# A change to a kernel

A Trainium2 kernel in Tile. Each change is traced through the code before it is run; then its result is given, and at the end why.

## The kernel

This version passes the check below.

~~~python
import math
from contextlib import ExitStack
import numpy as np
import concourse.bass as bass
import concourse.tile as tile
from concourse import mybir
from concourse._compat import with_exitstack
F32 = mybir.dt.float32
F32R = mybir.dt.float32r
F16 = mybir.dt.float16
BF16 = mybir.dt.bfloat16
I32 = mybir.dt.int32
AF = mybir.ActivationFunctionType
ALU = mybir.AluOpType
AX = mybir.AxisListType
PSUM = bass.MemoryType.PSUM
DRAM = bass.MemoryType.DRAM
P = 128
T = 512
D = 512
DG = 1024
NJ = 4
NC = 4
EPSILON = 0.001
BCOEF = float(np.exp(np.float32(-EPSILON)))
ADEC = -math.expm1(-EPSILON)
@with_exitstack
def block_kernel(
    ctx: ExitStack,
    tc: tile.TileContext,
    x: bass.AP,
    xT: bass.AP,
    cx: bass.AP,
    mask: bass.AP,
    winT: bass.AP,
    brow: bass.AP,
    ginit: bass.AP,
    wrT: bass.AP,
    wkT: bass.AP,
    wvT: bass.AP,
    cols_d: bass.AP,
    consts_d: bass.AP,
    tri_d: bass.AP,
    out: bass.AP,
):
    nc = tc.nc
    NB = x.shape[0]
    cpool = ctx.enter_context(tc.tile_pool(name="cpool", bufs=1))
    wpool = ctx.enter_context(tc.tile_pool(name="wpool", bufs=1))
    xpool = ctx.enter_context(tc.tile_pool(name="xpool", bufs=3))
    rpool = ctx.enter_context(tc.tile_pool(name="rpool", bufs=2))
    apool = ctx.enter_context(tc.tile_pool(name="apool", bufs=4))
    gpool = ctx.enter_context(tc.tile_pool(name="gpool", bufs=5))
    hpool = ctx.enter_context(tc.tile_pool(name="hpool", bufs=4))
    tpool = ctx.enter_context(tc.tile_pool(name="tpool", bufs=2))
    spool = ctx.enter_context(tc.tile_pool(name="spool", bufs=3))
    dpool = ctx.enter_context(tc.tile_pool(name="dpool", bufs=3, space=DRAM))
    ps_mm = ctx.enter_context(tc.tile_pool(name="ps_mm", bufs=3, space=PSUM))
    ps_tr = ctx.enter_context(tc.tile_pool(name="ps_tr", bufs=4, space=PSUM))
    ps_c = ctx.enter_context(tc.tile_pool(name="ps_c", bufs=1, space=PSUM))
    x_of, raw_of, xh_of, mv_of, rs_of, s_of, cx_of, sq_of = ({} for _ in range(8))
    pc_of, pa_of, pk_of, pr_of, pw_of, tr_of, pm_of = ({} for _ in range(7))
    r2_of, y_of, pv_of, m_of, kr_of, ka_of, sg_of = ({} for _ in range(7))
    def load_raw(b):
        raw_of[b] = []
        for h in range(2):
            t = rpool.tile([P, 2, T], F32, tag="raw", name=f"raw{b}_{h}")
            nc.sync.dma_start(
                t, xT[b].rearrange("(p cc) t -> p cc t", cc=NC)[:, 2 * h : 2 * h + 2]
            )
            raw_of[b].append(t)
    def load_x(b):
        t = xpool.tile([P, NJ, D], F32, tag="x", name=f"x{b}")
        nc.sync.dma_start(t, x[b].rearrange("(p j) d -> p j d", j=NJ))
        x_of[b] = t
    def load_ctx(b, j):
        t = gpool.tile([P, DG], F32, tag="cx", name=f"cx{b}_{j}")
        nc.sync.dma_start(t, cx[b].rearrange("(p j) d -> p j d", j=NJ)[:, j])
        cx_of[(b, j)] = t
    tri = cpool.tile([P, P], F16, name="tri")
    ones = cpool.tile([P, P], F16, name="ones")
    consts = cpool.tile([P, 3, P], F32, name="consts")
    iota, scan_m, ident = consts[:, 0], consts[:, 1], consts[:, 2]
    b_bc = cpool.tile([P, D], F32, name="b_bc")
    g_bc = cpool.tile([P, D], F32, name="g_bc")
    cols = cpool.tile([P, 3, NC], F32, name="cols")
    g_c, mu = cols[:, 0], cols[:, 1:3]
    om = cpool.tile([P, 2, NC], F32, name="om")
    msk = cpool.tile([P, NC, NB], I32, name="msk")
    mhalf = cpool.tile([P, NJ], F32, name="mhalf")
    plug = cpool.tile([P, NB, NJ], I32, name="plug")
    wh, wl, wstage = {}, {}, {}
    def load_w(nm, src, tag):
        wstage[nm] = []
        for h in range(2):
            t = hpool.tile([P, 2, D], F32, tag=tag, name=f"ws{nm}{h}")
            for g in range(2):
                nc.sync.dma_start(t[:, g], src[:, 2 * h + g])
            wstage[nm] += [t[:, 0], t[:, 1]]
        wh[nm] = wpool.tile([P, NC, D], F32R, name=f"wh{nm}")
        wl[nm] = wpool.tile([P, NC, D], F32R, name=f"wl{nm}")
    def split_w(nm, c, eng):
        src = wstage[nm][c]
        nc.scalar.copy(wh[nm][:, c], src)
        eng.tensor_tensor(wl[nm][:, c], src, wh[nm][:, c].bitcast(F32), ALU.subtract)
    def prep_wa_mean():
        gm = tpool.tile([P, NC, P], F32, tag="pv", name="gm")
        nc.vector.tensor_scalar(
            gm, g_c.unsqueeze(2).broadcast_to([P, NC, P]), 1.0 / D, None, ALU.mult
        )
        pm = ps_mm.tile([P, D], F32, tag="mm", name="pm")
        for c in range(NC):
            nc.tensor.matmul(
                pm, gm[:, c], wstage["a"][c], start=(c == 0), stop=(c == NC - 1)
            )
        pm_of["a"] = pm
    def prep_wa(c):
        w = wstage["a"][c]
        nc.vector.scalar_tensor_tensor(
            w, w, g_c[:, c : c + 1], pm_of["a"], ALU.mult, ALU.subtract
        )
        split_w("a", c, nc.vector)
    hj = cpool.tile([P, 2, NC, NB], F32, name="hj")
    ohj = cpool.tile([P, NC, NB, NJ], F16, name="ohj")
    lh_of = []
    def limbs():
        lm = tpool.tile([P, NC, 3, NB], I32, tag="pv", name="lm")
        nc.vector.tensor_scalar(lm[:, :, 0], msk, 2047, None, ALU.bitwise_and)
        nc.vector.tensor_scalar(
            lm[:, :, 1], msk, 11, 2047, ALU.arith_shift_right, ALU.bitwise_and
        )
        nc.vector.tensor_scalar(lm[:, :, 2], msk, 22, None, ALU.arith_shift_right)
        lh = tpool.tile([P, NC, 3, NB], F16, tag="kr", name="lh")
        nc.vector.tensor_copy(lh, lm)
        lh_of.append(lh)
    def boundaries():
        lh = lh_of.pop()
        pc = ps_tr.tile([P, NC, 3, NB], F32, tag="tr", name="pcum")
        for c in range(NC):
            for k in range(c + 1):
                nc.tensor.matmul(
                    pc[:, c], tri if k == c else ones, lh[:, k], start=(k == 0), stop=(k == c)
                )
        cum = tpool.tile([P, 3, NC, NB], I32, tag="kr", name="cum")
        for w in range(3):
            nc.vector.tensor_copy(cum[:, w], pc[:, :, w])
        for w, sh in ((1, 11), (2, 22)):
            nc.vector.tensor_scalar(cum[:, w], cum[:, w], sh, None, ALU.logical_shift_left)
        neg = tpool.tile([P, NC, NB], I32, tag="sg", name="neg")
        v = cum[:, 0]
        nc.vector.memset(neg, -1)
        for t in (cum[:, 1], cum[:, 2], msk, neg):
            nc.gpsimd.tensor_tensor(v, v, t, ALU.add)
        nc.vector.tensor_scalar(neg, v, 31, T, ALU.arith_shift_right, ALU.bitwise_and)
        nc.gpsimd.tensor_tensor(v, v, neg, ALU.add)
        nc.vector.tensor_scalar(cum[:, 1], v, 2, None, ALU.arith_shift_right)
        nc.vector.tensor_scalar(cum[:, 2], v, 3, None, ALU.bitwise_and)
        nc.vector.tensor_copy(hj, cum[:, 1:3])
        nc.vector.tensor_tensor(
            ohj,
            hj[:, 1].unsqueeze(3).broadcast_to([P, NC, NB, NJ]),
            iota[:, 0:NJ].unsqueeze(1).unsqueeze(1).broadcast_to([P, NC, NB, NJ]),
            ALU.is_equal,
        )
    def make_plug(b0, n):
        cp = ps_c.tile([P, n * (NJ + 1)], F32, tag="c", name=f"cp{b0}")
        cnt = cp[:, : n * NJ].rearrange("p (b j) -> p b j", j=NJ)
        pb = cp[:, n * NJ :]
        for b in range(b0, b0 + n):
            ohp = tpool.tile([P, NC, P], F16, tag="pv", name=f"ohp{b}")
            nc.vector.tensor_tensor(
                ohp,
                hj[:, 0, :, b].unsqueeze(2).broadcast_to([P, NC, P]),
                iota.unsqueeze(1).broadcast_to([P, NC, P]),
                ALU.is_equal,
            )
            for c in range(NC):
                nc.tensor.matmul(
                    cnt[:, b - b0], ohp[:, c], ohj[:, c, b], start=(c == 0), stop=(c == NC - 1)
                )
        bm = spool.tile([P, n, NJ], F16, tag="bm", name=f"bm{b0}", bufs=1)
        nc.vector.tensor_scalar(bm, cnt, 1.0, None, ALU.min)
        for j in range(1, NJ):
            nc.vector.tensor_tensor(bm[:, :, j], bm[:, :, j], bm[:, :, j - 1], ALU.add)
        nc.tensor.matmul(pb, tri, bm[:, :, NJ - 1], start=True, stop=True)
        pf = spool.tile([P, n, NJ], F32, tag="pf", name=f"pf{b0}", bufs=1)
        nc.vector.tensor_tensor(pf, bm, pb.unsqueeze(2).broadcast_to([P, n, NJ]), ALU.add)
        nc.vector.tensor_scalar(pf, pf, -1.0, 0.0, ALU.add, ALU.max)
        nc.vector.tensor_copy(plug[:, b0 : b0 + n], pf)
    def x_hi(b, c, tag="xh"):
        pool = apool if tag == "xh" else hpool
        t = pool.tile([P, 2, T], F32R, tag=tag, name=f"xh{b}_{c}")
        nc.scalar.copy(t[:, 0], raw_of[b][c // 2][:, c % 2])
        xh_of[b, c] = t
    def x_lo(b, c, eng):
        t = xh_of[b, c]
        eng.tensor_tensor(
            t[:, 1], raw_of[b][c // 2][:, c % 2], t[:, 0].bitcast(F32), ALU.subtract
        )
    def stat1(b, j):
        if j == 0:
            mv_of[b] = (
                spool.tile([P, NJ, 6], F32, tag="st", name=f"st{b}"),
                spool.tile([P, NJ, 2], F32, tag="mv", name=f"mv{b}"),
            )
        st, mv = mv_of[b]
        nc.vector.bn_stats(st[:, j], x_of[b][:, j])
        nc.vector.bn_aggr(mv[:, j], st[:, j])
    def stat1_end(b):
        _, mv = mv_of.pop(b)
        rs = spool.tile([P, NJ], F32, tag="rs", name=f"rs{b}")
        nc.vector.tensor_scalar(rs, mv[:, :, 1], 1.0 + 1e-5, 1e-10, ALU.mult, ALU.add)
        nc.gpsimd.tensor_tensor(rs, rs, mhalf, ALU.pow)
        rs_of[b] = rs
        nc.gpsimd.dma_start(
            x_of[b], b_bc.unsqueeze(1).broadcast_to([P, NJ, D]), accum_op=ALU.add
        )
    def sq(b, j):
        if j == 0:
            sq_of[b] = spool.tile([P, NJ], F32, tag="sq", name=f"sq{b}")
        jk = tpool.tile([P, DG], BF16, tag="junk", name=f"jk{b}_{j}", bufs=1)
        nc.scalar.activation(jk, cx_of[b, j], AF.Square, accum_out=sq_of[b][:, j : j + 1])
    def sq_end(b):
        nc.vector.tensor_scalar(sq_of[b], sq_of[b], 1.0 / DG, 1e-5, ALU.mult, ALU.add)
        nc.gpsimd.tensor_tensor(sq_of[b], sq_of[b], mhalf, ALU.pow)
    def scan_u(b, j):
        u = cx_of[b, j][:, :D]
        nc.vector.scalar_tensor_tensor(
            u, u, sq_of[b][:, j : j + 1], g_bc, ALU.mult, ALU.mult
        )
        if j:
            nc.vector.scalar_tensor_tensor(
                u, cx_of[b, j - 1][:, :D], ADEC, u, ALU.mult, ALU.add
            )
    def scan_mm(b):
        pc = ps_c.tile([P, D], F32, tag="c", name=f"pc{b}")
        nc.tensor.matmul(pc, scan_m, cx_of[b, NJ - 1][:, :D], start=True, stop=True)
        pc_of[b] = pc
        s_of[b] = dpool.tile([T, D], F32, tag="dr", name=f"dr{b}")
    def scan_s(b, j):
        u = cx_of[b, j][:, :D]
        nc.vector.scalar_tensor_tensor(u, pc_of[b], ADEC ** (j + 1), u, ALU.mult, ALU.add)
        nc.sync.dma_start(s_of[b].rearrange("(p j) d -> p j d", j=NJ)[:, j], u)
    def mm3(ps, lh, rh):
        n = 0
        for q, w in ((0, 0), (1, 0), (0, 1)):
            for c in range(NC):
                nc.tensor.matmul(
                    ps, lh(c, q, w), rh(c, q, w), start=(n == 0), stop=(n == 3 * NC - 1)
                )
                n += 1
    W2 = lambda nm, w: (wh, wl)[w][nm]
    def a_mm(b, j, pool=None):
        pool, tag = pool or (ps_mm, "mm")
        ps = pool.tile([P, D], F32, tag=tag, name=f"pa{b}_{j}")
        sl = slice(j * P, (j + 1) * P)
        mm3(ps, lambda c, q, w: xh_of[b, c][:, q, sl], lambda c, q, w: W2("a", w)[:, c])
        pa_of[b, j] = ps
    def a_end(b, j):
        xt = x_of[b][:, j]
        nc.vector.scalar_tensor_tensor(
            xt, pa_of.pop((b, j)), rs_of[b][:, j : j + 1], xt, ALU.mult, ALU.add
        )
    def gather(b, j):
        nc.gpsimd.indirect_dma_start(
            out=x_of[b][:, j],
            out_offset=None,
            in_=s_of[b],
            in_offset=bass.IndirectOffsetOnAxis(ap=plug[:, b, j : j + 1], axis=0),
            compute_op=ALU.add,
        )
    def stat2(b, j):
        st = spool.tile([P, 6], F32, tag="st2", name=f"st2{b}_{j}", bufs=4)
        mv = spool.tile([P, 2], F32, tag="mv2", name=f"mv2{b}_{j}", bufs=4)
        r = spool.tile([P, 2], F32, tag="r2", name=f"r2{b}_{j}", bufs=4)
        nc.vector.bn_stats(st, x_of[b][:, j])
        nc.vector.bn_aggr(mv, st)
        nc.vector.tensor_scalar(r[:, 0:1], mv[:, 1:2], 1e-5, None, ALU.add)
        nc.gpsimd.tensor_tensor(r[:, 0:1], r[:, 0:1], mhalf[:, 0:1], ALU.pow)
        r2_of[b, j] = (mv, r)
    def norm2(b, j):
        mv, r = r2_of.pop((b, j))
        nc.vector.scalar_tensor_tensor(
            r[:, 1:2], mv[:, 0:1], -1.0, r[:, 0:1], ALU.mult, ALU.mult
        )
        y = tpool.tile([P, D], F32, tag="y", name=f"y{b}_{j}")
        nc.scalar.activation(
            y, x_of[b][:, j], AF.Identity, scale=r[:, 0:1], bias=r[:, 1:2]
        )
        y_of[b, j] = y
    def transp(b, j):
        if j == 0:
            tr_of[b] = [
                ps_tr.tile([P, T], F32, tag="tr", name=f"tr{b}_{c}") for c in range(NC)
            ]
        y = y_of.pop((b, j))
        for c in range(NC):
            nc.tensor.transpose(
                tr_of[b][c][:, j * P : (j + 1) * P], y[:, c * P : (c + 1) * P], ident
            )
    def mix_prev(b, w, c):
        pt, o = tr_of[b][c], om[:, w, c : c + 1]
        pv = tpool.tile([P, T], F32, tag="pv", name=f"pv{b}_{w}_{c}")
        nc.vector.memset(pv[:, 0:1], 0.0)
        nc.scalar.activation(pv[:, P:], pt[:, : T - P], AF.Copy, scale=o)
        nc.scalar.activation(pv[:, 1:P], pt[:, T - P : T - 1], AF.Copy, scale=o)
        pv_of[b, w, c] = pv
    def mix(b, w, c):
        pv = pv_of[b, w, c]
        nc.vector.scalar_tensor_tensor(
            pv, tr_of[b][c], mu[:, w, c : c + 1], pv, ALU.mult, ALU.add
        )
        t = hpool.tile([P, 2, T], F32R, tag=f"m{w}", name=f"m{b}_{w}_{c}")
        nc.scalar.copy(t[:, 0], pv)
        m_of[b, w, c] = t
    def mix_lo(b, w, c):
        t = m_of[b, w, c]
        nc.vector.tensor_tensor(
            t[:, 1], pv_of.pop((b, w, c)), t[:, 0].bitcast(F32), ALU.subtract
        )
    def k_mm(b, d):
        ps = ps_mm.tile([P, T], F32, tag="mm", name=f"pk{b}_{d}")
        sl = slice(d * P, (d + 1) * P)
        mm3(ps, lambda c, q, w: W2("k", w)[:, c, sl], lambda c, q, w: m_of[b, 1, c][:, q])
        pk_of[b, d] = ps
    def k_relu(b, d):
        kr = tpool.tile([P, T], F32, tag="kr", name=f"kr{b}_{d}")
        nc.scalar.activation(kr, pk_of[b, d], AF.Relu)
        kr_of[b, d] = kr
    def k_sq(b, d):
        kr = kr_of[b, d]
        nc.vector.scalar_tensor_tensor(kr, pk_of.pop((b, d)), 0.0, kr, ALU.max, ALU.mult)
        t = hpool.tile([P, 2, T], F32R, tag="ka", name=f"ka{b}_{d}")
        nc.scalar.copy(t[:, 0], kr)
        ka_of[b, d] = t
    def k_lo(b, d, eng):
        t = ka_of[b, d]
        eng.tensor_tensor(t[:, 1], kr_of.pop((b, d)), t[:, 0].bitcast(F32), ALU.subtract)
    def r_mm(b, j):
        ps = ps_mm.tile([P, D], F32, tag="mm", name=f"pr{b}_{j}")
        sl = slice(j * P, (j + 1) * P)
        mm3(ps, lambda c, q, w: m_of[b, 0, c][:, q, sl], lambda c, q, w: W2("r", w)[:, c])
        pr_of[b, j] = ps
    def r_sig(b, j):
        sg = tpool.tile([P, D], F32, tag="sg", name=f"sg{b}_{j}")
        nc.scalar.activation(sg, pr_of.pop((b, j)), AF.Sigmoid)
        sg_of[b, j] = sg
    def v_mm(b, j):
        ps = ps_mm.tile([P, D], F32, tag="mm", name=f"pw{b}_{j}")
        sl = slice(j * P, (j + 1) * P)
        mm3(ps, lambda c, q, w: ka_of[b, c][:, q, sl], lambda c, q, w: W2("v", w)[:, c])
        pw_of[b, j] = ps
    def v_end(b, j):
        sg = sg_of.pop((b, j))
        nc.vector.tensor_tensor(sg, pw_of.pop((b, j)), sg, ALU.mult)
        nc.gpsimd.tensor_tensor(x_of[b][:, j], x_of[b][:, j], sg, ALU.add)
    def store(b, j0, j1):
        nc.sync.dma_start(
            out[b].rearrange("(p j) d -> p j d", j=NJ)[:, j0:j1], x_of[b][:, j0:j1]
        )
    DVE, POOL = nc.vector, nc.gpsimd
    nc.vector.memset(mhalf, -0.5)
    nc.vector.memset(ones, 1.0)
    warm = spool.tile([P, NJ], F32, tag="sq", name="warm")
    nc.scalar.activation(warm, mhalf, AF.Sigmoid)
    wsrc = {
        "a": winT.rearrange("(p cc) e -> p cc e", cc=NC),
        "k": wkT.rearrange("(cc p) e -> p cc e", p=P),
        "r": wrT.rearrange("(cc p) e -> p cc e", p=P),
        "v": wvT.rearrange("(cc p) e -> p cc e", p=P),
    }
    NA = min(3, NB)
    nc.scalar.dma_start(cols, cols_d)
    load_w("a", wsrc["a"], "ka")
    nc.scalar.dma_start(msk, mask)
    nc.scalar.dma_start(tri, tri_d)
    load_raw(0)
    for j in range(NJ):
        load_ctx(0, j)
    nc.scalar.dma_start(consts, consts_d)
    nc.scalar.dma_start(g_bc, ginit[0:D].partition_broadcast(P))
    load_x(0)
    nc.scalar.dma_start(b_bc, brow.partition_broadcast(P))
    if NA > 1:
        load_raw(1)
        load_x(1)
    load_w("k", wsrc["k"], "ka")
    if NA > 2:
        load_x(2)
    limbs()
    prep_wa_mean()
    x_hi(0, 0)
    x_hi(0, 1)
    x_lo(0, 0, POOL)
    x_lo(0, 1, POOL)
    for c in range(NC):
        prep_wa(c)
        if c < 2:
            x_hi(0, c + 2)
            x_lo(0, c + 2, POOL)
    for j in range(NJ):
        a_mm(0, j, (ps_tr, "tr"))
    boundaries()
    make_plug(0, 1)
    nc.vector.tensor_scalar(om, mu, -1.0, 1.0, ALU.mult, ALU.add)
    nc.vector.tensor_scalar(g_bc, g_bc, BCOEF, None, ALU.mult)
    for j in range(NJ):
        sq(0, j)
    sq_end(0)
    for j in range(NJ):
        scan_u(0, j)
    scan_mm(0)
    if NA > 1:
        for c in range(NC):
            x_hi(1, c, "m1")
            x_lo(1, c, POOL)
    for j in range(NJ):
        stat1(0, j)
    stat1_end(0)
    for j in range(NJ):
        scan_s(0, j)
    if NA > 2:
        load_raw(2)
    load_w("r", wsrc["r"], "ka")
    if NA > 1:
        for j in range(NJ):
            a_mm(1, j)
            if j == 1:
                for q in range(NJ):
                    a_end(0, q)
                    gather(0, q)
            if j == 2:
                for q in range(NJ):
                    stat1(1, q)
                stat1_end(1)
                a_end(1, 0)
                a_end(1, 1)
        for j in (2, 3):
            a_end(1, j)
    else:
        for q in range(NJ):
            a_end(0, q)
            gather(0, q)
    if NA > 2:
        for c in range(NC):
            x_hi(2, c)
            x_lo(2, c, POOL)
    for c in range(NC):
        split_w("k", c, POOL)
    for j in range(NJ):
        stat2(0, j)
    for j in range(NJ):
        norm2(0, j)
        transp(0, j)
        if NA > 2:
            a_mm(2, j)
            if j == 0:
                for q in range(NJ):
                    stat1(2, q)
                stat1_end(2)
            else:
                a_end(2, j - 1)
    load_w("v", wsrc["v"], "ka")
    for j in range(NJ):
        if NB > 1:
            load_ctx(1, j)
    if NB > 3:
        load_raw(3)
    mix_prev(0, 1, 0)
    for c in range(NC):
        mix(0, 1, c)
        if c + 1 < NC:
            mix_prev(0, 1, c + 1)
        mix_lo(0, 1, c)
    if NA > 2:
        a_end(2, 3)
    for nm in "rv":
        for c in range(NC):
            split_w(nm, c, POOL)
    if NB > 1:
        make_plug(1, NB - 1)
    for i in range(NB):
        n1, n2, n3 = i + 1 < NB, i + 2 < NB, i + 3 < NB
        xa = n1 and i >= 2
        ka_eng = POOL if i < 2 else DVE
        for s in range(16):
            if s < 4:
                k_mm(i, s)
            elif s < 8:
                if xa:
                    a_mm(i + 1, s - 4)
            elif s % 2 == 0:
                r_mm(i, (s - 8) // 2)
            else:
                v_mm(i, (s - 8) // 2)
            if s == 0:
                if i:
                    v_end(i - 1, 3)
                    store(i - 1, 2, 4)
                    if n2:
                        load_x(i + 2)
                mix_prev(i, 0, 0)
                mix(i, 0, 0)
                mix_lo(i, 0, 0)
            if 1 <= s <= 4:
                k_relu(i, s - 1)
                if s < 4:
                    mix_prev(i, 0, s)
                k_sq(i, s - 1)
                if s < 4:
                    mix(i, 0, s)
                k_lo(i, s - 1, ka_eng)
                if s < 4:
                    mix_lo(i, 0, s)
            if n1 and i < 2:
                b = i + 1
                if s == 0:
                    for j in range(NJ):
                        sq(b, j)
                    sq_end(b)
                if 1 <= s <= 4:
                    scan_u(b, s - 1)
                if s == 4:
                    scan_mm(b)
                    for j in range(NJ):
                        scan_s(b, j)
                        if i + 2 < NB:
                            load_ctx(i + 2, j)
                    for j in range(NJ):
                        gather(b, j)
            if n2 and i:
                b = i + 2
                d = 8 if i == 1 else 0
                if d <= s < d + 4:
                    sq(b, s - d)
                    if s == d + 3:
                        sq_end(b)
                d = 11 if i == 1 else 4
                if d <= s < d + 4:
                    scan_u(b, s - d)
                    if s == d + 3:
                        scan_mm(b)
                if i == 1 and s == 15:
                    for j in range(NJ):
                        scan_s(b, j)
                        if n3:
                            load_ctx(i + 3, j)
                if i > 1 and 8 <= s < 12:
                    scan_s(b, s - 8)
                    if n3:
                        load_ctx(i + 3, s - 8)
            if xa and 5 <= s <= 8:
                a_end(i + 1, s - 5)
                gather(i + 1, s - 5)
            if n1 and 7 <= s <= 10:
                stat2(i + 1, s - 7)
            if n1 and 8 <= s <= 11:
                norm2(i + 1, s - 8)
                if s % 2:
                    transp(i + 1, s - 9)
                    transp(i + 1, s - 8)
            if n2 and i and 9 <= s <= 12:
                x_hi(i + 2, s - 9)
                x_lo(i + 2, s - 9, DVE)
                if s == 12 and n3:
                    load_raw(i + 3)
            if s >= 9:
                if s % 2:
                    r_sig(i, (s - 9) // 2)
                else:
                    v_end(i, (s - 10) // 2)
            if s == 13:
                store(i, 0, 2)
            if n1 and 12 <= s <= 15:
                mix_prev(i + 1, 1, s - 12)
                mix(i + 1, 1, s - 12)
                mix_lo(i + 1, 1, s - 12)
            if i and n2 and s >= 12:
                stat1(i + 2, s - 12)
                if s == 15:
                    stat1_end(i + 2)
    v_end(NB - 1, 3)
    store(NB - 1, 2, 4)
def prepare(inputs):
    A = {k: np.asarray(v) for k, v in inputs.items()}
    x = A["x"]
    NB = x.shape[0]
    c32 = np.ascontiguousarray
    q = np.arange(P)
    dlt = q[None, :] - q[:, None] - 1
    with np.errstate(under="ignore"):
        sc = np.where(dlt >= 0, np.exp(math.log(ADEC) * 4.0 * np.maximum(dlt, 0)), 0.0)
    return {
        "x": c32(x),
        "xT": c32(x.reshape(NB, P, NJ, D).transpose(0, 3, 2, 1)).reshape(NB, D, T),
        "cx": c32(A["ctx_2048"]),
        "mask": c32(A["mask_BxS2_if0"].reshape(NB, NC, P).transpose(2, 1, 0)),
        "winT": c32(A["L0_xattn_W_in"].T),
        "brow": c32(A["L0_xattn_b_in"]),
        "ginit": c32(A["L0_xattn_g_init"]),
        "wrT": c32(A["L0_ffn_W_r"].T),
        "wkT": c32(A["L0_ffn_W_k"].T),
        "wvT": c32(A["L0_ffn_W_v"].T),
        "cols_d": c32(
            np.stack(
                [
                    A["L0_xattn_g_res"].reshape(P, NC),
                    A["L0_ffn_mu_r"].reshape(NC, P).T,
                    A["L0_ffn_mu_k"].reshape(NC, P).T,
                ],
                axis=1,
            )
        ),
        "consts_d": np.stack(
            [np.tile(q.astype(np.float32), (P, 1)), sc.astype(np.float32), np.eye(P, dtype=np.float32)],
            axis=1,
        ),
        "tri_d": (q[:, None] < q[None, :]).astype(np.float16),
    }
def kernel(**inputs):
    import concourse.bacc as bacc
    from concourse.bass_utils import run_bass_kernel_spmd
    arrays = prepare(inputs)
    nc = bacc.Bacc("TRN2", target_bir_lowering=False, num_devices=1)
    args = {
        k: nc.dram_tensor(k, v.shape, mybir.dt.from_np(v.dtype), kind="ExternalInput").ap()
        for k, v in arrays.items()
    }
    o = nc.dram_tensor("out", arrays["x"].shape, F32, kind="ExternalOutput").ap()
    with tile.TileContext(nc) as tc:
        block_kernel(tc, **args, out=o)
    r = run_bass_kernel_spmd(nc, [arrays], core_ids=[0])
    return r.results[0]["out"]
~~~

## The check

Each version is built for the chip and then run in the instruction-level simulator with its race detector on. The run must end, and the outputs must be finite and agree with the reference within bounds. A version can fail by a data race, a semaphore race, a deadlock, NaN or inf, wrong values, a read of memory that it has not written, or a refusal by the build. The simulator fills memory that was never written with NaN and refuses most reads of bytes that still belong to an earlier tile. Tile gives a tile its slot at its first write; tiles of one tag take their slots in the order in which the code first writes them, while other ready work may be reordered; a deadlock over slots is found when the kernel is built.

## Change 1, to the kernel above

~~~diff
--- before.py
+++ after.py
@@ -16,6 +16,7 @@
 PSUM = bass.MemoryType.PSUM
 DRAM = bass.MemoryType.DRAM
 P = 128
+ENGINES = ("tensor", "vector", "scalar", "gpsimd", "sync")
 T = 512
 D = 512
 DG = 1024
@@ -24,6 +25,18 @@
 EPSILON = 0.001
 BCOEF = float(np.exp(np.float32(-EPSILON)))
 ADEC = -math.expm1(-EPSILON)
+class InOrder:
+    def __init__(self, tc):
+        for name in ENGINES:
+            setattr(self, name, InOrderEngine(tc, getattr(tc.nc, name)))
+class InOrderEngine:
+    def __init__(self, tc, engine):
+        self._tc, self._engine = tc, engine
+    def __getattr__(self, name):
+        op = getattr(self._engine, name)
+        def issue(*args, **kwargs):
+            return self._tc.keep_in_program_order(op(*args, **kwargs))
+        return issue
 @with_exitstack
 def block_kernel(
     ctx: ExitStack,
@@ -43,7 +56,7 @@
     tri_d: bass.AP,
     out: bass.AP,
 ):
-    nc = tc.nc
+    nc = InOrder(tc)
     NB = x.shape[0]
     cpool = ctx.enter_context(tc.tile_pool(name="cpool", bufs=1))
     wpool = ctx.enter_context(tc.tile_pool(name="wpool", bufs=1))
~~~

### Trace

1. The diff, hunk by hunk.
   - Hunk 1 adds the tuple `ENGINES = ("tensor", "vector", "scalar", "gpsimd", "sync")`.
   - Hunk 2 adds `InOrder` and `InOrderEngine`. Each engine method is wrapped so that its result goes through `self._tc.keep_in_program_order(...)`.
   - Hunk 3 replaces `nc = tc.nc` by `nc = InOrder(tc)` in `block_kernel`. No shape, tag, `bufs` or index changes. Every compute instruction and DMA issue is touched.

2. Are the wrappers sound as Python? `setattr(self, name, InOrderEngine(tc, getattr(tc.nc, name)))` creates the five attributes. The kernel uses `nc.tensor`, `nc.vector`, `nc.scalar`, `nc.gpsimd` and `nc.sync`, and nothing else of `nc`. `_tc` and `_engine` are ordinary instance attributes, so `__getattr__` is not entered for them. `DVE, POOL = nc.vector, nc.gpsimd` yields wrapped engines, so `eng.tensor_tensor` is wrapped as well. The operands pass through `*args, **kwargs` unchanged. No caller in the kernel uses a returned instruction. This closes.

3. What does the ordering mean? The body of `keep_in_program_order` is not printed. Its name, and the per-engine wrapper, say that the instructions of one engine stay in the order in which the code writes them. Before the change ready work could move past blocked work. The question is therefore whether any first write waits for a slot whose last reader stands later in the program, and whether that reader is now behind the wait.

4. First candidate: `rpool` has `bufs=2` for tag `raw`, and `load_raw(0)` makes two tiles. `load_raw(1)` needs both slots back, but the readers `x_hi(0, c)` and `x_lo(0, c, POOL)` are written later.
   - The blocked instruction is a DMA on `sync`. The readers run on `scalar` and `gpsimd`.
   - Their needs are `raw0`, `wsa0`, `wsa1`, `cols` and `pm`. The `sync` loads among these precede `load_raw(1)`, and `cols` comes through `scalar`.
   - The four `xh` tiles fit `apool`, `bufs=4`.
   
   With order kept per engine, `x_lo(0, 3)` completes and `load_raw(1)` proceeds. A single order over all engines would already stick here, but the per-engine reading does not.

5. Staging tag `ka` in `hpool`, `bufs=4`: `a` takes two slots and `k` takes two. `r` needs the slots of `a`, last read by `split_w("a", c, nc.vector)`, which is earlier in the program. `v` needs those of `k`, last read by `split_w("k", c, POOL)`, also earlier. `ka0_0` onward follows the `split_w` loop over `"rv"`. This closes without reordering.

6. PSUM tag `tr`: `ps_tr` has `bufs=4`. Together with three banks of `ps_mm` and one of `ps_c` that makes eight, the whole of PSUM as the Trainium skill's PSUM page gives it (8 banks of 2 KiB per partition).
   - `for j in range(NJ): a_mm(0, j, (ps_tr, "tr"))` first-writes `pa0_0`, `pa0_1`, `pa0_2` and `pa0_3`. Each is `[P, 512]` F32, 2048 bytes, one bank. All four slots are taken.
   - The next call is `boundaries()`. It holds `pc = ps_tr.tile([P, NC, 3, NB], F32, tag="tr", name="pcum")` and its first matmul into `pc[:, c]`. This is a fifth tile of the tag, so it needs `pa0_0` released.

7. Who releases `pa0_0`? Its only reader is `a_end(0, 0)`: `nc.vector.scalar_tensor_tensor(xt, pa_of.pop((b, j)), rs_of[b][:, j : j + 1], xt, ...)`. The other three tiles have the analogous `a_end(0, q)`. When `NA > 1` the code writes these at `if j == 1:` within the `a_mm(1, j)` loop; otherwise they stand in the `else` branch. In both cases they come well after `boundaries()`, `make_plug(0, 1)`, the scan and `stat1_end(0)`.

8. Could the unchanged kernel get past this? `a_end(0, 0)` needs `pa0_0`, `x0` with the bias accumulated by the gpsimd DMA, and `rs_of[0]` from `stat1`. None of these depends on `pcum`, `plug` or the scan. Only the following `gather(0, q)` needs `plug`. Ready vector work could therefore run `stat1(0, j)`, `stat1_end(0)` and `a_end(0, 0)` ahead of the copies in `boundaries()`. That frees a `tr` slot for `pcum`. The passing version depends on this reordering.

9. The same place with order kept.
   - On `tensor`, the first matmul into `pcum` waits for the release of `pa0_0`.
   - On `vector`, `boundaries()` writes `nc.vector.tensor_copy(cum[:, w], pc[:, :, w])`, which reads `pcum` and so waits for those matmuls.
   - Later on the same `vector` stand `stat1(0, j)`, the `tensor_scalar` into `rs`, and `a_end(0, 0)`. None may pass the copy.
   
   The cycle is: `pcum` matmul → release of `pa0_0` → `a_end(0, 0)` → vector order → copy of `pcum` → `pcum` matmul. No other slot can break it, since all four `tr` holders have their only reader in `a_end(0, q)`, behind the same copy.

10. Does a different `NB` avoid it? The `a_mm(0, j)` loop and `boundaries()` run unconditionally, and both placements of `a_end(0, q)` follow. `pcum` fills its slot whatever its size. The cycle holds for every batch count.

11. Is there a second cycle through gpsimd? `boundaries()` issues adds on `gpsimd` into `v`, and these wait on the copies too. The `pow` in `stat1_end(0)` and the accumulating DMA follow them on `gpsimd`. That gives another path of the same cycle, and it would remain even if only the gpsimd order were kept.

12. Remaining places, briefly.
    - `cx` has five slots: batch 0 holds four, and `load_ctx(1, 1)` needs `cx0_0`, last read by `scan_s(0, 0)`'s DMA, written earlier.
    - `m1` holds `xh1` until `a_mm(1, 3)`, before `mix(0, 1, 0)`.
    - `xh2` follows the reads of `xh0`.
    - `x3` follows `store(0, 2, 4)`.
    
    None adds a fault under per-engine order.

13. Weighing. The change alters no data, so wrong values, NaN and unwritten reads have no source. Added order cannot create a race. The `tr` cycle is certain on every schedule that keeps vector and tensor order, and it stands early in the program. Slots are assigned at build, so the build should report a deadlock over `pcum`'s slot. The remaining doubt is the unprinted body of `keep_in_program_order`. Forecast: deadlock.

Verdict before the run: it deadlocks (chance of passing: 4 in 100).

### Result

The version deadlocked.

~~~text
DeadlockException: Deadlock detected!
Tile pcum_242 (needed by I-243, InstMatmult from kernel.py::38) is waiting for a slot of tag 'tr' of pool 'ps_tr' (bufs=4); all of that tag's slots are held by pa0_0_190, pa0_1_203, pa0_2_216, pa0_3_229.
If the tiles on a line above must be live at the same time, raise bufs= for their tag or give some of them another tag.
  line 643, in kernel: with tile.TileContext(nc) as tc:
~~~

## Trying a fix

Steps 6, 7 and 9 found this fault: `pcum_242`, wanted by I-243, is the fifth tile of `tr` against `bufs=4`, behind `pa0_0_190` to `pa0_3_229`. `boundaries()` needs none of them, so writing it before that loop needs no further PSUM bank, and all eight are taken.

~~~diff
--- before.py
+++ after.py
@@ -412,7 +412,7 @@
             x_hi(0, c + 2)
             x_lo(0, c + 2, POOL)
+    boundaries()
     for j in range(NJ):
         a_mm(0, j, (ps_tr, "tr"))
-    boundaries()
     make_plug(0, 1)
     nc.vector.tensor_scalar(om, mu, -1.0, 1.0, ALU.mult, ALU.add)
~~~

`pcum` now takes a free slot, and its only readers, the three copies into `cum`, stand before `pa0_3`, the tile that needs a slot back. The four `tr0` tiles follow `a_end(0, q)`. The first wait on later code left is `load_raw(1)`, whose readers need nothing further from `sync`. Counts for `mm`, `c`, `pv`, `kr` and `cx` close in written order. The unprinted ordering method remains the main risk. Chance of passing: 90 in 100.

The patched version passed the check.

The run confirms that the build orders every instruction with the wrapper kept and that the outputs agree with the reference; it was not run on a chip. The patch cures the fault and undoes no line of the change. It gives up a written order in which the matmuls of `a_mm(0, j)` precede those of `boundaries()`, so `pa0_3` must wait for the copies out of `pcum`. The printed code shows no other place to mend.

## Why change 1 failed

The deciding rule joins two orders: a tile takes its slot at its first write, and the wrapper keeps each engine's instructions as written. The first comes from the tool's behaviour, the second from the wrapper's name and the runs. The same lines stand in the passing kernel. There, ready work such as `stat1(0, j)`, `stat1_end(0)` and `a_end(0, q)` could overtake the copies, since none of it needs `pcum`.

On a chip. The build stops while the instructions are being ordered, so no program exists and nothing reaches a chip.

The trace in hindsight. The forecast of a deadlock was right. Steps 6, 7 and 9 decided it, and they hold.

Steps 3 and 4 rested on the unprinted `keep_in_program_order`, read from its name as order within each engine. The message fits that reading: it names `pcum` and not a tile of tag `raw`, although step 4 says that one order over all engines would stick at `load_raw(1)`. That call is made only when `NB > 1`, and `NB` is not printed.

Step 11's gpsimd path is a second route around the same cycle. The patched version removes it too, because the first matmul into `pcum` no longer waits for `a_end(0, 0)`. The waits named in step 12 stand after `pcum` in the code, so the failing run could not test them. The patched version passed with those of them that the batch count of the run reaches; `NB` is not printed.

To carry over. When a change keeps each engine in written order, check for every tag that the instructions releasing its slots do not wait on an instruction that needs the tile still waiting for a slot. The wait may come from the order of their own engine, or through an operand whose writer stands behind such an instruction on another engine. A kernel that passed with ready work reordered may have depended on that reordering.
